# GNN megakernel: the guard that chooses between the windowed and general edge paths, where the output bias is added, the count-building loop on ScalarE, and line layout

A Trainium2 kernel in raw Bass, reviewed for correctness before it was run.

## The reference

~~~python
import numpy as np
import jax
import jax.numpy as jnp
def _softmax(x, axis=-1):
    return jax.nn.softmax(x, axis=axis)
def _gelu(x):
    return jax.nn.gelu(x, approximate=True)
def _silu(x):
    return jax.nn.silu(x)
def _sigmoid(x):
    return jax.nn.sigmoid(x)
def _layernorm(x, axis=-1, eps=1e-05):
    m = jnp.mean(x, axis=axis, keepdims=True)
    v = jnp.var(x, axis=axis, keepdims=True)
    return (x - m) / jnp.sqrt(v + eps)
def _scatter_add(tgt, idx, src, axis=0):
    return tgt.at[idx].add(src)
def _segment_sum(src, seg, n):
    return jax.ops.segment_sum(src, seg, n)
kernel_name = 'mk_gnn_resnorm_d2_gnn_r32_9633d2'
def setup_inputs(seed: int=0):
    np.random.seed(seed)
    _w = jnp.asarray
    def _rec_inputs():
        import jax
        import jax.numpy as jnp
        _gk = jax.random.key(seed)
        x = 0.0001712 + 1 * jax.random.normal(jax.random.fold_in(_gk, 1), (3125, 16), jnp.float32)
        src = jax.random.randint(jax.random.fold_in(_gk, 2), (100000,), 0, 3125, jnp.int32)
        dst = jax.random.randint(jax.random.fold_in(_gk, 3), (100000,), 0, 3125, jnp.int32)
        _o = jnp.argsort(dst, stable=True)
        src = src[_o]
        dst = dst[_o]
        return (x, src, dst)
    x, src, dst = _rec_inputs()
    def _L0_gnn_setup():
        import jax, jax.numpy as jnp
        import numpy as np
        STALK_DIM = 16
        N_NODES = 50000
        N_EDGES = 12500
        HIDDEN = 64
        key = jax.random.key(seed)
        k1, k2, k3, k4 = jax.random.split(key, 4)
        d = STALK_DIM
        x = jax.random.normal(k1, (N_NODES, d), dtype=jnp.float32)
        edge_index = jax.random.randint(k2, (2, N_EDGES), 0, N_NODES, dtype=jnp.int64)
        W1 = jax.random.normal(k3, (HIDDEN, 2 * d), dtype=jnp.float32) * (1.0 / np.sqrt(2 * d))
        b1 = jnp.zeros((HIDDEN,), dtype=jnp.float32)
        W2 = jax.random.normal(k4, (d, HIDDEN), dtype=jnp.float32) * (1.0 / np.sqrt(HIDDEN))
        b2 = jnp.zeros((d,), dtype=jnp.float32)
        return {'x': x, 'edge_index': edge_index, 'W1': W1, 'b1': b1, 'W2': W2, 'b2': b2}
    _L0_gnn_all = _L0_gnn_setup()
    _L0_gnn_in = {k: v for k, v in _L0_gnn_all.items() if k in ('W1', 'b1', 'W2', 'b2')}
    del _L0_gnn_all
    def _L1_gnn_setup():
        import jax, jax.numpy as jnp
        import numpy as np
        BN_EPS = 1e-05
        def gcn_conv(x, edge_index, W, b, num_nodes):
            src, dst = (edge_index[0], edge_index[1])
            loop = jnp.arange(num_nodes, dtype=edge_index.dtype)
            src_f = jnp.concatenate([src, loop])
            dst_f = jnp.concatenate([dst, loop])
            deg = jax.ops.segment_sum(jnp.ones_like(dst_f, dtype=x.dtype), dst_f, num_segments=num_nodes)
            dinv = jnp.where(deg > 0, jax.lax.rsqrt(deg), 0.0)
            norm = dinv[src_f] * dinv[dst_f]
            h = x @ W
            msg = h[src_f] * norm[:, None]
            out = jax.ops.segment_sum(msg, dst_f, num_segments=num_nodes)
            return out + b
        key = jax.random.key(seed)
        k = jax.random.split(key, 6)
        N, E, D, H = (3125, 62500, 16, 32)
        x = jax.random.normal(k[0], (N, D), dtype=jnp.float32)
        edge_index = jax.random.randint(k[1], (2, E), 0, N, dtype=jnp.int64)
        W1 = jax.random.normal(k[2], (D, H), dtype=jnp.float32) / np.sqrt(D)
        b1 = jnp.zeros((H,), dtype=jnp.float32)
        gamma = jnp.ones((H,), dtype=jnp.float32)
        beta = jnp.zeros((H,), dtype=jnp.float32)
        W2 = jax.random.normal(k[3], (H, D), dtype=jnp.float32) / np.sqrt(H)
        b2 = jnp.zeros((D,), dtype=jnp.float32)
        return {'x': x, 'edge_index': edge_index, 'W1': W1, 'b1': b1, 'gamma': gamma, 'beta': beta, 'W2': W2, 'b2': b2, 'num_nodes': N}
    _L1_gnn_all = _L1_gnn_setup()
    _L1_gnn_in = {k: v for k, v in _L1_gnn_all.items() if k in ('W1', 'b1', 'gamma', 'beta', 'W2', 'b2')}
    del _L1_gnn_all
    return {'x': x, 'src': src, 'dst': dst, 'L0_gnn_W1': _L0_gnn_in['W1'], 'L0_gnn_b1': _L0_gnn_in['b1'], 'L0_gnn_W2': _L0_gnn_in['W2'], 'L0_gnn_b2': _L0_gnn_in['b2'], 'L1_gnn_W1': _L1_gnn_in['W1'], 'L1_gnn_b1': _L1_gnn_in['b1'], 'L1_gnn_gamma': _L1_gnn_in['gamma'], 'L1_gnn_beta': _L1_gnn_in['beta'], 'L1_gnn_W2': _L1_gnn_in['W2'], 'L1_gnn_b2': _L1_gnn_in['b2']}
def reference(x, src, dst, L0_gnn_W1, L0_gnn_b1, L0_gnn_W2, L0_gnn_b2, L1_gnn_W1, L1_gnn_b1, L1_gnn_gamma, L1_gnn_beta, L1_gnn_W2, L1_gnn_b2):
    import jax
    import jax.numpy as jnp
    def _L0_gnn_ref(x, edge_index, W1, b1, W2, b2):
        import jax, jax.numpy as jnp
        import numpy as np
        STALK_DIM = 16
        N_NODES = 50000
        N_EDGES = 12500
        HIDDEN = 64
        d = x.shape[1]
        n = x.shape[0]
        src, dst = (edge_index[0], edge_index[1])
        xs, xd = (x[src], x[dst])
        def reflection(a, b):
            h = jax.nn.relu(jnp.concatenate([a, b], axis=1) @ W1.T + b1)
            return h @ W2.T + b2
        def householder(v):
            vn = v / jnp.maximum(jnp.linalg.norm(v, axis=1, keepdims=True), 1e-12)
            return jnp.eye(d, dtype=v.dtype)[None] - 2.0 * vn[:, :, None] * vn[:, None, :]
        F_s = householder(reflection(xs, xd))
        F_d = householder(reflection(xd, xs))
        L_sd = -jnp.einsum('eki,ekj->eij', F_s, F_d)
        ones_e = jnp.ones(src.shape[0], dtype=x.dtype)
        deg = jnp.zeros(n, dtype=x.dtype).at[src].add(ones_e).at[dst].add(ones_e)
        deg_inv_sqrt = 1.0 / jnp.sqrt(jnp.maximum(deg, 1e-05))
        coef = deg_inv_sqrt[src] * deg_inv_sqrt[dst]
        msg_s = coef[:, None] * jnp.einsum('eij,ej->ei', L_sd, xd)
        msg_d = coef[:, None] * jnp.einsum('eji,ej->ei', L_sd, xs)
        out = x - jnp.zeros_like(x).at[src].add(msg_s) - jnp.zeros_like(x).at[dst].add(msg_d)
        return jax.nn.relu(out)
    def _L1_gnn_ref(x, edge_index, W1, b1, gamma, beta, W2, b2, num_nodes):
        import jax, jax.numpy as jnp
        import numpy as np
        BN_EPS = 1e-05
        def gcn_conv(x, edge_index, W, b, num_nodes):
            src, dst = (edge_index[0], edge_index[1])
            loop = jnp.arange(num_nodes, dtype=edge_index.dtype)
            src_f = jnp.concatenate([src, loop])
            dst_f = jnp.concatenate([dst, loop])
            deg = jax.ops.segment_sum(jnp.ones_like(dst_f, dtype=x.dtype), dst_f, num_segments=num_nodes)
            dinv = jnp.where(deg > 0, jax.lax.rsqrt(deg), 0.0)
            norm = dinv[src_f] * dinv[dst_f]
            h = x @ W
            msg = h[src_f] * norm[:, None]
            out = jax.ops.segment_sum(msg, dst_f, num_segments=num_nodes)
            return out + b
        h = gcn_conv(x, edge_index, W1, b1, num_nodes)
        mean = jnp.mean(h, axis=0)
        var = jnp.var(h, axis=0)
        h = (h - mean) * jax.lax.rsqrt(var + BN_EPS) * gamma + beta
        h = jax.nn.relu(h)
        out = gcn_conv(h, edge_index, W2, b2, num_nodes)
        return out
    edge_index = jnp.stack([src, dst])
    x = _layernorm(x + _L0_gnn_ref(x, edge_index, L0_gnn_W1, L0_gnn_b1, L0_gnn_W2, L0_gnn_b2), axis=-1)
    x = _layernorm(x + _L1_gnn_ref(x, edge_index, L1_gnn_W1, L1_gnn_b1, L1_gnn_gamma, L1_gnn_beta, L1_gnn_W2, L1_gnn_b2, 3125), axis=-1)
    return x
_drawn_inputs = setup_inputs
def setup_inputs(seed=0):
    import zlib
    import numpy as np
    out = dict(_drawn_inputs(seed))
    spreads = {'L0_gnn_b1': (0.0, 0.8),
     'L0_gnn_b2': (0.0, 0.556),
     'L1_gnn_b1': (0.0, 0.8),
     'L1_gnn_gamma': (1.0, 0.2),
     'L1_gnn_beta': (0.0, 0.1),
     'L1_gnn_b2': (0.0, 0.1)}
    factors = {}
    for name, (base, spread) in spreads.items():
        noise = np.random.default_rng([zlib.crc32(name.encode()), seed]).standard_normal(out[name].shape)
        drawn = base * np.exp(spread * noise) if base else spread * noise
        out[name] = jnp.asarray(drawn.astype(out[name].dtype))
    for name, factor in factors.items():
        out[name] = (out[name] * factor).astype(out[name].dtype)
    return out
~~~

## The kernel before

This version passed the check below.

Parts that the change does not touch are left out, as marked.

~~~python
import concourse.bass as bass
from concourse import mybir
from contextlib import ExitStack
import math
F32 = mybir.dt.float32
BF16 = mybir.dt.bfloat16
F16 = mybir.dt.float16
I32 = mybir.dt.int32
ALU = mybir.AluOpType
ACT = mybir.ActivationFunctionType
AX = mybir.AxisListType
SP = mybir.EngineType.SP
DVE = mybir.EngineType.DVE
P = 128
N_NODES = 3125
N_EDGES = 100000
D = 16
HID0 = 64
HID1 = 32
LO = 8
NB = -(-(N_NODES + 1) // LO)
NT = -(-NB // P)
TAIL = NB - (NT - 1) * P
PAD = N_NODES
QLO = 64
NQ = -(-(NB * LO) // QLO)
G = 4
NCH = -(-N_EDGES // (P * G)) * G
NG = NCH // G
RT = -(-NCH // P)
HG = 28
LN_EPS = 1e-5
WG = 32
WH = 14
NH = 2 * NG
LANES = 128
NHI = -(-NB * LO // LANES)
NKEY = NHI * WH
NIOTA = max(NB, NKEY)
HALVES = 16
POOLS_HALVES = (1, 3, 5)
AHEAD = 3
NA = NB * LO + WH
NBLK = 7
BLK = -(-NB * LO // NBLK)
WROW = 2 * HID0 + D
SPLIT = 3
PIECE_PARTS = (0, 1, 2, 2, 2, 2, 0, 1)
PIECE_WEIGHTS = (1, 1, 1, 0, 2, 3, 0, 0)
PIECES = len(PIECE_PARTS)
KDST = SPLIT * WG
KLAST = 2 * D
YS = PIECES * D // 2
FROW = YS + D
NPAIR = NG // 2
SLOTS = 4
TURNS = NPAIR // SLOTS
GP = 2
FRING = 16
MAX_COUNT = 256
BASES_ARE_NODES = "a base is the smallest destination of its edges, made even, or zero: a node's number"
KR = (N_NODES - (NT - 1) * P * LO) // LO
def gnn(nc, x, src, dst, w0_in, b0_in, w0_out, b0_out, w1, b1, gamma, beta, w2, b2, consts, out):
    with ExitStack() as ctx:
        def sb(name, shape, dt=F32):
            return ctx.enter_context(nc.sbuf_tensor(name, shape, dt))
        def sem(name):
            return ctx.enter_context(nc.semaphore(name))
# ... lines 69 to 83 left out
        viol = sb("viol", [P, 8])
        flag = sb("flag", [1, 2], I32)
        g_base = sb("g_base", [P, GP + NG], I32)
        h_base = sb("h_base", [P, NH], I32)
# ... lines 88 to 124 left out
        def esb(name, shape, dt=F32):
            size = (2 if dt in (BF16, F16) else 4) * math.prod(shape[1:])
            words[stage] = words.get(stage, 0) + -(-size // 64) * 16
            return stage.enter_context(nc.sbuf_tensor(name, shape, dt))
# ... lines 129 to 182 left out
        RING = 4
# ... lines 184 to 212 left out
        hist_d = nc.dram_tensor("hist_d", (2, NQ * QLO), F32, kind="Internal").ap()
        table = [nc.dram_tensor(f"table{k}", (NB * LO, w), F32, kind="Internal").ap()
                 for k, w in enumerate((2 * D, D, D))]
        f_table = nc.dram_tensor("f_table", (NB * LO, FROW), F32, kind="Internal").ap()
        w_rows = nc.dram_tensor("w_rows", (SPLIT, NB * LO + WG, WROW), BF16, kind="Internal").ap()
        dst_d = nc.dram_tensor("dst_d", (NCH * P,), BF16, kind="Internal").ap()
        g_base_d = nc.dram_tensor("g_base_d", (NG,), I32, kind="Internal").ap()
        h_base_d = nc.dram_tensor("h_base_d", (NH,), I32, kind="Internal").ap()
        banks = [ctx.enter_context(nc.psum_tensor(f"bank{i}", [P, 512], F32)) for i in range(8)]
# ... lines 222 to 335 left out
        PROJ_OUT = 16 * (2 * SPLIT + 1)
        block = ctx.enter_context(nc.Block())
        @block.sync
        def _(sync):
# ... lines 340 to 377 left out
            nc.sync.dma_start(g_base[:, GP:], g_base_d.unsqueeze(0).to_broadcast([P, NG])).then_inc(base_in, 16)
            nc.sync.dma_start(h_base[:, :], h_base_d.unsqueeze(0).to_broadcast([P, NH])).then_inc(base_in, 16)
            sync.wait_ge(rel_ready, 1)
            nc.sync.dma_start(dst_d.rearrange("(p e) -> p e", p=NG // 2),
# ... lines 382 to 395 left out
            for r in range(4):
                for j, vec in enumerate((b1, gamma, beta)):
                    load(bn_vec[r * HID1:(r + 1) * HID1, j:j + 1], vec.unsqueeze(1))
            load(bias_out[:, :], b2.unsqueeze(0).to_broadcast([P, D]))
            sync.wait_ge(hist_sb, 1)
            nc.sync.dma_start(hist_d.rearrange("s (p q) -> p s q", q=QLO), hist[:, :, :]).then_inc(hist_out, 16)
            sync.wait_ge(hist_out, 16)
            for s in range(2):
                nc.sync.dma_start(cnt[:, s, 0:NT - 1, :],
                                  hist_d[s, 0:m].rearrange("(t b a) -> b t a", b=P, a=LO)).then_inc(hist_in, 16)
                nc.sync.dma_start(cnt[0:KR, s, NT - 1, :],
                                  hist_d[s, m:m + KR * LO].rearrange("(b a) -> b a", a=LO)).then_inc(hist_in, 16)
                nc.sync.dma_start(cnt[KR:KR + 1, s, NT - 1, 0:left],
                                  hist_d[s, m + KR * LO:N_NODES].rearrange("(b a) -> b a", b=1)).then_inc(hist_in, 16)
            def store_table(k, tile):
                sync.wait_ge(tab_ready[k], 1 if k else 2)
                nc.sync.dma_start(table[k][0:m, :].rearrange("(t b a) f -> b t (a f)", b=P, a=LO),
                                  tile[:, 0:NT - 1, :]).then_inc(tab_out[k], 16)
                nc.sync.dma_start(table[k][m:NB * LO, :].rearrange("(b a) f -> b (a f)", a=LO),
                                  tile[0:TAIL, NT - 1, :]).then_inc(tab_out[k], 16)
            sync.wait_ge(xp_ready, 6)
            sync.wait_ge(tab_ready[0], 1)
            ft = f_tab[:, :, :].rearrange("p (t a) f -> p t (a f)", a=LO)
            nc.sync.dma_start(f_table[0:m, :].rearrange("(t b a) f -> b t (a f)", b=P, a=LO), ft[:, 0:NT - 1, :]).then_inc(f_tab_out, 16)
            nc.sync.dma_start(f_table[m:NB * LO, :].rearrange("(b a) f -> b (a f)", a=LO), ft[0:TAIL, NT - 1, :]).then_inc(f_tab_out, 16)
            sync.wait_ge(proj_sb, 1)
            for k in range(SPLIT):
                wt = w_table[:, k, :, :].rearrange("p (t a) f -> p t (a f)", a=LO)
                nc.sync.dma_start(w_rows[k, 0:m, :].rearrange("(t b a) f -> b t (a f)", b=P, a=LO), wt[:, 0:NT - 1, :]).then_inc(proj_out, 16)
                nc.sync.dma_start(w_rows[k, m:NB * LO, :].rearrange("(b a) f -> b (a f)", a=LO), wt[0:TAIL, NT - 1, :]).then_inc(proj_out, 16)
            nc.sync.dma_start(w_rows[:, NB * LO:NB * LO + WG, :].rearrange("k n f -> n k f"),
                              no_rows[:, :].unsqueeze(1).to_broadcast([WG, SPLIT, WROW])).then_inc(proj_out, 16)
            sync.wait_ge(proj_out, PROJ_OUT)
            sync.wait_ge(rel_out, 16)
            sync.wait_ge(flag_ready, 1)
            fast = sync.value_load(flag[0:1, 0:1], min_val=0, max_val=1)
            with sync.If(fast > 0):
                def windows(i, slots):
                    n = 2 * len(slots)
                    _, bases = nc.values_load_multi_w_load_instructions(
                        g_base[0:1, bass.ds(i * (2 * SLOTS) + GP, n)], engines=(SP,), min_val=0, max_val=NB * LO - 1,
                        skip_runtime_bounds_check_because=BASES_ARE_NODES)
                    for q in range(n):
                        sync.wait_ge(f_front, i * (2 * SLOTS) + q + 1)
                        sync.nop(nofuse=True)
                        nc.sync.dma_start(f_win[0:KDST, q, :], w_rows[:, bass.ds(bases[q], WG), :]).then_inc(f_in[q], 16)
                        nc.sync.dma_start(f_dst[0:KDST, q, :],
                                          dst_d[bass.ds(i * (2 * SLOTS * G * P) + q * G * P, G * P)].unsqueeze(0)
                                          .to_broadcast([KDST, G * P])).then_inc(f_in[q], 16)
                with sync.Fori(0, TURNS) as i:
                    windows(i, range(SLOTS))
                windows(TURNS, range(NPAIR - TURNS * SLOTS))
# ... lines 448 to 458 left out
            nc.sync.dma_start(out[0:m, :].rearrange("(t b a) f -> b t (a f)", b=P, a=LO),
                              s_n[:, 0:(NT - 1) * LO, :].rearrange("p (t a) f -> p t (a f)", a=LO)).then_inc(stored, 16)
            nc.sync.dma_start(out[m:m + KR * LO, :].rearrange("(b a) f -> b (a f)", a=LO),
                              s_n[0:KR, (NT - 1) * LO:NT * LO, :].rearrange("p a f -> p (a f)")).then_inc(stored, 16)
            nc.sync.dma_start(out[m + KR * LO:N_NODES, :].rearrange("(b a) f -> b (a f)", b=1),
                              s_n[KR:KR + 1, (NT - 1) * LO:(NT - 1) * LO + left, :]
                              .rearrange("p a f -> p (a f)")).then_inc(stored, 16)
            sync.wait_ge(stored, 48)
        @block.gpsimd
        def _(pool):
            for tile in (x_n, w_proj, cnt, w_hid, w_ref, w1_diag, w2_diag):
                ins = nc.gpsimd.memset(tile[tuple(slice(None) for _ in tile.shape)], 0.0)
            ins.then_inc(padded_pool, 1)
            pool.wait_ge(nodes_in, n_loads[nodes_in])
            pool.wait_ge(padded, 2)
            pieces = f_tab[:, :, 0:YS].bitcast(BF16)
            nc.gpsimd.tensor_copy(pieces[:, :, 0:D], x_n[:, :, :]).then_inc(xp_ready, 1)
            pool.wait_ge(xp_ready, 1)
            nc.gpsimd.tensor_tensor(xp_rest[:, :, :], x_n[:, :, :], pieces[:, :, 0:D], ALU.subtract).then_inc(xp_ready, 1)
            pool.wait_ge(xp_ready, 2)
            nc.gpsimd.tensor_copy(pieces[:, :, D:2 * D], xp_rest[:, :, :]).then_inc(xp_ready, 1)
            pool.wait_ge(xp_ready, 3)
            nc.gpsimd.tensor_tensor(pieces[:, :, 2 * D:3 * D], xp_rest[:, :, :], pieces[:, :, D:2 * D], ALU.subtract).then_inc(xp_ready, 1)
            pool.wait_ge(xp_ready, 4)
            nc.gpsimd.tensor_copy(pieces[:, :, 3 * D:6 * D].rearrange("p n (k f) -> p n k f", f=D),
                                  pieces[:, :, 2 * D:3 * D].unsqueeze(2).to_broadcast([P, NT * LO, 3, D])).then_inc(xp_ready, 1)
            nc.gpsimd.tensor_copy(pieces[:, :, 6 * D:8 * D], pieces[:, :, 0:2 * D]).then_inc(xp_ready, 1)
            part_t = w_table[:, :, :, 0:2 * HID0]
            pool.wait_ge(win_w, 2 * NT)
            for t in range(NT):
                w = min(P, NB - t * P)
                k = slice(t * LO, (t + 1) * LO)
                nc.gpsimd.tensor_tensor(w_proj_f[0:w, k, :], w_proj_f[0:w, k, :], part_t[0:w, 0, k, :], ALU.subtract).then_inc(pool_step, 1)
                pool.wait_ge(pool_step, 3 * t + 1)
                nc.gpsimd.tensor_copy(part_t[0:w, 1, k, :], w_proj_f[0:w, k, :]).then_inc(pool_step, 1)
                pool.wait_ge(pool_step, 3 * t + 2)
                nc.gpsimd.tensor_tensor(part_t[0:w, 2, k, :], w_proj_f[0:w, k, :], part_t[0:w, 1, k, :], ALU.subtract).then_inc(pool_step, 1)
            pool.wait_ge(pool_step, 3 * NT)
            nc.gpsimd.memset(no_rows[:, :], 0.0)
            nc.gpsimd.memset(counts_f[:, table_words:words_end], 0.0).then_inc(parts_ready, 1)
            pool.wait_ge(parts, 1)
            pool.wait_ge(f_tab_out, 32)
            pool.wait_ge(flag_ready, 1)
            fast = pool.value_load(flag[0:1, 0:1], min_val=0, max_val=1)
            with pool.If(fast > 0):
                for _ in range(SLOTS):
                    pool.sem_inc(f_free, 1)
                def gather(i, m):
                    j = i * SLOTS + m
                    pool.wait_ge(f_free, j + 1)
                    nc.gpsimd.tensor_copy(f_stage[:, m, :], node_i[:, 0, bass.ds(j * (2 * G), 2 * G)]).then_inc(f_staged, 1)
                    pool.wait_ge(f_staged, j + 1)
                    pool.nop(nofuse=True)
                    for c in range(2 * G):
                        nc.gpsimd.indirect_dma_start(
                            out=f_rows[:, m, c, 0:FROW], out_offset=None, in_=f_table,
                            in_offset=bass.IndirectOffsetOnAxis(ap=f_stage[:, m, c:c + 1], axis=0)
                        ).then_inc(f_gath[m], 16)
                with pool.Fori(0, TURNS) as i:
                    for m in range(SLOTS):
                        gather(i, m)
# ... lines 520 to 522 left out
                pool.wait_ge(dst_added, 1)
                nc.gpsimd.memset(counts_f[:, shares[0][0]:shares[0][1]], 0.0).then_inc(zeroed, 1)
                for _ in range(8):
                    pool.sem_inc(c_lo, 1)
                with pool.Fori(0, NH // 8) as i:
                    pool.wait_ge(c_lo, i * 8 + 8)
                    pool.nop(nofuse=True)
                    nc.gpsimd.tensor_copy(lo_stage[:, :], lo_f[:, bass.ds(i * 16, 16)]).then_inc(c_los, 1)
                    pool.wait_ge(c_los, i + 1)
                    pool.nop(nofuse=True)
                    for r in range(8):
                        pool.wait_ge(c_ps, i * 8 + r + 1)
                        pool.nop(nofuse=True)
                        for c in range(1 + (r in POOLS_HALVES)):
                            ins = nc.gpsimd.tensor_scalar(oh_lo[:, r, c, :], iota_k[:, 0:LANES],
                                                          lo_stage[:, 2 * r + c:2 * r + c + 1], None, ALU.is_equal)
                        ins.then_inc(c_lo, 1)
            with pool.Else():
                pool.wait_ge(proj_out, PROJ_OUT)
                pool.wait_ge(tab_out[0], 32)
                for u in range(2):
# ... lines 544 to 576 left out
        def _(act):
# ... lines 578 to 585 left out
            for t in range(NT):
                w = min(P, NB - t * P)
                for h in range(2):
# ... lines 589 to 591 left out
                    nc.scalar.activation(w_table[0:w, 0, k:k + 4, 0:2 * HID0], ps, ACT.Copy)
                    nc.scalar.activation(w_proj_f[0:w, k:k + 4, :], ps, ACT.Copy).then_inc(win_w, 1)
            act.wait_ge(deg_ready, 1)
            nc.scalar.activation(dinv[:, :, :], dinv[:, :, :], ACT.Sqrt).then_inc(deg_root, 1)
            act.wait_ge(loaded, n_loads[loaded])
            act.wait_ge(flag_ready, 1)
            act.wait_ge(proj_out, PROJ_OUT)
            act.wait_ge(f_tab_out, 32)
            fast = act.value_load(flag[0:1, 0:1], min_val=0, max_val=1)
            def clear_counts(k):
# ... lines 602 to 611 left out
            def fast_front(i, m, ahead=True):
                j, w = i * SLOTS + m, m % 2
                for gg in range(2):
                    act.wait_ge(f_pre, j * 2 + gg + 1)
                    nc.scalar.activation(f_hid[:, gg, :], p_hid[gg][:, :], ACT.Relu,
                                         bias=bias_hid[:, 0:1]).then_inc(f_relu, 1)
                if ahead:
# ... lines 619 to 625 left out
            with act.If(fast > 0):
                rows_out(0, 0)
                with act.Fori(0, TURNS) as i:
                    for m in range(SLOTS):
                        fast_front(i, m)
                for m in range(NPAIR - TURNS * SLOTS):
                    fast_front(TURNS, m, TURNS * SLOTS + m + 1 < NPAIR)
                act.wait_ge(acc_ready[3], 1)
                act.wait_ge(dst_added, 1)
                clear_counts(1)
            with act.Else():
                act.wait_ge(tab_out[0], 32)
                with act.Fori(0, NG // 2) as i:
                    front(i + 1, 0)
                    front(i + 1, 1)
            def root(k):
                act.wait_ge(root_in[k], 1)
                nc.scalar.activation(st[:, 2, :], st[:, 2, :], ACT.Sqrt).then_inc(root_out[k], 1)
            def build_counts():
                clear_counts(2)
                def counts_out(i):
                    for r in range(8):
                        act.wait_ge(c_ps, i * 8 + r + 9)
                        act.nop(nofuse=True)
                        act.wait_ge(c_added, i * 8 + r + 1)
                        nc.scalar.activation(cnt_stage[:, r % 4, :], banks[r][:, 0:NKEY], ACT.Copy).then_inc(c_sb, 1)
                with act.Fori(0, NH // 8) as i:
                    counts_out(i)
            def product(k):
                with act.If(fast > 0):
                    if k == 0:
                        build_counts()
                    for blk in range(1, NBLK, 2):
                        act.wait_ge(sp_ps[k], blk + 1)
                        nc.scalar.activation(agg3[:, blk * BLK:(blk + 1) * BLK], banks[blk][0:3 * D, 0:BLK],
                                             ACT.Copy).then_inc(sp_act[k], 1)
            root(0)
            product(0)
            act.wait_ge(root_in[1], 1)
            nc.scalar.activation(bn[:, 3:4], bn[:, 3:4], ACT.Sqrt).then_inc(root_out[1], 1)
            act.wait_ge(bn_ready, 1)
            for h in range(2):
                nc.scalar.activation(h_al[:, h, :], hc_al[:, h, :], ACT.Relu, scale=bn[:, 5:6],
                                     bias=bn_vec[:, 2:3]).then_inc(relu_ready, 1)
            product(1)
            root(2)
        @block.vector
        def _(vec):
# ... lines 674 to 683 left out
            V = nc.vector
# ... lines 685 to 689 left out
            cover(((zeros, 0.0), (ones3, 1.0), (g_base, 0), (f_win, 0.0), (viol, 0.0), (tab, 0.0), (f_tab, 0.0),
                   (s_n, 0.0))).then_inc(padded, 1)
            vec.wait_ge(padded, 2)
            vec.wait_ge(idx_in, n_loads[idx_in])
# ... lines 694 to 712 left out
            V.tensor_tensor(rel_rows[0:halves, :, :], dr, g_base_f[0:halves, :].unsqueeze(2).to_broadcast([halves, 2, G * P]),
                            ALU.subtract).then_inc(rel_ready, 1)
            vec.wait_ge(idx_cols, 1)
            for s in range(2):
# ... lines 717 to 756 left out
            step(V.tensor_tensor(dst_rel[:, :].rearrange("p (h c) -> p h c", c=2),
                                 node_i[:, 1, :].rearrange("p (h c) -> p h c", c=2),
                                 h_base[:, :].unsqueeze(2).to_broadcast([P, NH, 2]), ALU.subtract))
            step(V.scalar_tensor_tensor(key_f[:, :], part_i[:, 0, :], float(WH), dst_rel[:, :], ALU.mult, ALU.add))
            V.tensor_tensor(dst_rel[:, :].rearrange("p (g c) -> p g c", c=G),
                            node_i[:, 1, :].rearrange("p (g c) -> p g c", c=G),
                            g_base[:, GP:].unsqueeze(2).to_broadcast([P, NG, G]), ALU.subtract)
            V.tensor_copy(iota_h[:, :], iota_k[:, 0:NKEY]).then_inc(parts, 1)
            vec.wait_ge(hist_in, 96)
            c2 = cnt[:, :, :, :].rearrange("p s t a -> p s (t a)")
            step(V.tensor_reduce(viol[:, 6:7], c2[:, 1, :], AX.X, ALU.max))
            step(V.tensor_scalar(viol[:, 6:7], viol[:, 6:7], MAX_COUNT + 0.5, None, ALU.is_ge))
            V.tensor_reduce(viol[:, 7:8], viol[:, 0:7], AX.X, ALU.add).then_inc(viol_ready, 1)
            step(V.tensor_tensor(dinv[:, 0, :], c2[:, 0, :], c2[:, 1, :], ALU.add))
            V.tensor_scalar(dinv[:, 0, :], dinv[:, 0, :], 1e-5, None, ALU.max)
            V.tensor_scalar(dinv[:, 1, :], c2[:, 1, :], 1.0, None, ALU.add).then_inc(deg_ready, 1)
            vec.wait_ge(deg_root, 1)
            step(V.reciprocal(dinv[:, :, :], dinv[:, :, :]))
            d0 = dinv[:, 0, :].unsqueeze(2).to_broadcast([P, NT * LO, D])
            d1 = dinv[:, 1, :].unsqueeze(2).to_broadcast([P, NT * LO, D])
            y_f = f_tab[:, :, YS:FROW]
            V.tensor_tensor(y_f, x_n[:, :, :], d0, ALU.mult).then_inc(tab_ready[0], 1)
            vec.wait_ge(tab_ready[0], 1)
            part_y = w_table[:, :, :, 2 * HID0:]
            step(V.tensor_copy(part_y[:, 0, :, :], y_f))
            step(V.tensor_tensor(x_rest[:, :, :], y_f, part_y[:, 0, :, :], ALU.subtract))
            step(V.tensor_copy(part_y[:, 1, :, :], x_rest[:, :, :]))
            vec.wait_ge(parts_ready, 1)
            V.tensor_tensor(part_y[:, 2, :, :], x_rest[:, :, :], part_y[:, 1, :, :], ALU.subtract).then_inc(proj_sb, 1)
            tabv = tab[:, :, :, :].rearrange("p t a f -> p (t a) f")
            V.tensor_copy(tabv[:, :, 0:D], x_n[:, :, :])
            V.tensor_copy(tabv[:, :, D:2 * D], y_f).then_inc(tab_ready[0], 1)
            vec.wait_ge(viol_sum, 1)
            V.tensor_scalar(flag[0:1, 0:1], p_hid[0][0:1, 0:1], -1.0, None, ALU.is_le).then_inc(flag_ready, 1)
            vec.wait_ge(flag_ready, 1)
            vec.wait_ge(loaded, n_loads[loaded])
            step(V.tensor_copy(bias_parts[:, 0, :], bias_f[:, :]))
            step(V.tensor_tensor(bias_rest[:, :], bias_f[:, :], bias_parts[:, 0, :], ALU.subtract))
            step(V.tensor_copy(bias_parts[:, 1, :], bias_rest[:, :]))
            step(V.tensor_tensor(bias_parts[:, 2, :], bias_rest[:, :], bias_parts[:, 1, :], ALU.subtract))
            step(V.tensor_scalar(bias_parts[:, 0, :], bias_parts[:, 0, :], ident[0:3, 0:1], None, ALU.mult))
            for r in (1, 2):
                step(V.scalar_tensor_tensor(bias_parts[:, 0, :], bias_parts[:, r, :], ident[0:3, r:r + 1], bias_parts[:, 0, :], ALU.mult, ALU.add))
            V.tensor_copy(bias3[:, :].rearrange("p (c f) -> p c f", f=D),
                          bias_parts[:, 0, :].unsqueeze(1).to_broadcast([3, 4 * G, D])).then_inc(w_ready, 1)
            vec.wait_ge(proj_out, PROJ_OUT)
            vec.wait_ge(f_tab_out, 32)
            fast = vec.value_load(flag[0:1, 0:1], min_val=0, max_val=1)
            def bcast(t):
                return t.unsqueeze(2).to_broadcast([P, G * 2, D])
            def reflect(n, u, at):
                vec.wait_ge(ref_ready, 2 * n + u - 1)
                ins = V.tensor_tensor(v[:, :, :], p_ref[u][:, 0:G * 2 * D].rearrange("p (c f) -> p c f", f=D),
                                      bias_rep[:, 0:2 * G, :], ALU.add)
                ins.then_inc(v_taken, 1)
                vec.wait_ge(v_taken, 2 * n + u + 1)
                step(V.tensor_tensor(prod[:, :, :], v[:, :, :], v[:, :, :], ALU.mult), at, dve_general)
                step(V.tensor_reduce(n2[:, :], prod[:, :, :], AX.X, ALU.add), at, dve_general)
                step(V.tensor_scalar(n2[:, :], n2[:, :], 1e-24, 0.5, ALU.max, ALU.mult), at, dve_general)
                step(V.reciprocal(cc[:, :], n2[:, :]), at, dve_general)
                vec.wait_ge(gathered[u], n * (16 * 2 * G))
                y = g_xy[:, u, :, :, D:2 * D].rearrange("p c s f -> p (c s) f")
                step(V.tensor_tensor(prod[:, :, :], v[:, :, :], y, ALU.mult), at, dve_general)
                step(V.tensor_reduce(dots[:, :], prod[:, :, :], AX.X, ALU.add), at, dve_general)
                step(V.tensor_tensor(dots[:, :], dots[:, :], cc[:, :], ALU.mult), at, dve_general)
                step(V.tensor_tensor(prod[:, :, :], v[:, :, :], bcast(dots[:, :]), ALU.mult), at, dve_general)
                for s in range(2):
                    ins = V.tensor_tensor(z[:, :, 1 - s, :], g_xy[:, u, :, s, D:2 * D],
                                          prod[:, :, :].rearrange("p (c s) f -> p c s f", s=2)[:, :, s, :], ALU.subtract)
                ins.then_inc(g_free_dve, 1)
                vec.wait_ge(g_free_dve, 2 * n + u + 1)
                zz = z[:, :, :, :].rearrange("p c s f -> p (c s) f")
                step(V.tensor_tensor(prod[:, :, :], v[:, :, :], zz, ALU.mult), at, dve_general)
                step(V.tensor_reduce(dots[:, :], prod[:, :, :], AX.X, ALU.add), at, dve_general)
                step(V.tensor_tensor(dots[:, :], dots[:, :], cc[:, :], ALU.mult), at, dve_general)
                step(V.tensor_tensor(prod[:, :, :], v[:, :, :], bcast(dots[:, :]), ALU.mult), at, dve_general)
# ... lines 833 to 856 left out
            def add_window(j, w, gg, base):
                vec.wait_ge(f_wadd, j * 2 + gg + 1)
                k = 2 * (1 - w) + gg
                V.tensor_tensor(acc_dst[:, bass.ds(base, WG)], acc_dst[:, bass.ds(base, WG)],
                                misc[0:D, k * WG:(k + 1) * WG], ALU.add).then_inc(f_wadd, 1)
            def src_one_hot(j, m, c):
                vec.wait_ge(f_ohu, j * (2 * G) + c + 1)
                V.tensor_scalar(f_ohb[:, (m * 2 * G + c) % FRING, :], iota_b, b_f[:, 0, bass.ds(j * (2 * G) + c, 1)], None,
                                ALU.is_equal).then_inc(f_oh, 1)
            def fast_pair(i, m, ahead, bases, at):
# ... lines 867 to 870 left out
                vec.wait_ge(f_sqr, j * 2 + 2)
                V.tensor_reduce(f_n2[:, :], f_sq[:, w, :, :], AX.X, ALU.add).then_inc(f_sqd, 1)
                src_one_hot(j, m, 0)
                vec.wait_ge(f_sqd, j + 3)
# ... lines 875 to 896 left out
                V.tensor_tensor(f_z[:, :, 1, :], f_rows[:, m, :, YS:YS + D], prod2[:, :, 0, :], ALU.subtract)
                V.tensor_tensor(f_z[:, :, 0, :], f_rows[:, m, :, YS + D:YS + 2 * D], prod2[:, :, 1, :], ALU.subtract).then_inc(f_free, 1)
                src_one_hot(j, m, 4)
                vec.wait_ge(f_free, j + SLOTS + 1)
# ... lines 901 to 943 left out
            def half_add(first, r, base):
# ... lines 945 to 947 left out
                V.tensor_tensor(counts[:, :, bass.ds(base, WH)], counts[:, :, bass.ds(base, WH)],
                                cnt_stage[:, r % 4, :].rearrange("p (h d) -> p h d", d=WH), ALU.add).then_inc(c_added, 1)
            def nodes_from(bank, on):
                w = (NT - 1) * LO
# ... lines 952 to 959 left out
            FSP = 9
            SPG = 13
            with vec.If(fast > 0):
# ... lines 963 to 992 left out
                V.tensor_tensor(s_n[0:TAIL, w:w + LO, :], s_n[0:TAIL, w:w + LO, :],
                                p_ref[0][0:TAIL, w * D:(w + LO) * D].rearrange("p (c f) -> p c f", f=D),
                                ALU.add).then_inc(dst_added, 1)
                vec.wait_ge(dst_added, 1)
            with vec.Else():
# ... lines 998 to 1013 left out
            def layer_norm(k, to, last=None):
# ... lines 1015 to 1018 left out
                step(V.tensor_reduce(st[:, 0, :], t_n[:, :, :], AX.X, ALU.add))
                V.tensor_scalar(st[:, 2, :], st[:, 0, :], 1.0 / D, LN_EPS, ALU.mult, ALU.add).then_inc(root_in[k], 1)
                vec.wait_ge(root_out[k], 1)
                step(V.reciprocal(st[:, 3, :], st[:, 2, :]))
# ... lines 1023 to 1033 left out
            V.memset(y_hl, 0.0)
            V.tensor_tensor(y_n[:, :, :], x1_n[:, :, :], d1, ALU.mult).then_inc(tab_ready[1], 1)
            vec.wait_ge(tab_ready[1], 1)
            def aggregate(k):
# ... lines 1038 to 1068 left out
            def product(k):
# ... lines 1070 to 1074 left out
                step(V.tensor_copy(y3[:, :, 1, :], r_hl[:, :, :]), on=dve_fast)
                V.tensor_tensor(y3[:, :, 2, :], r_hl[:, :, :], y3[:, :, 1, :], ALU.subtract).then_inc(y3_ready[k], 1)
                for blk in range(0, NBLK, 2):
                    vec.wait_ge(sp_ps[k], blk + 1)
# ... lines 1079 to 1087 left out
            sum_over_edges(0)
            step(V.tensor_tensor(s_n[:, :, :], s_n[:, :, :], y_n[:, :, :], ALU.add))
            V.tensor_tensor(s_n[:, :, :], s_n[:, :, :], d1, ALU.mult).then_inc(agg_ready, 1)
            vec.wait_ge(al_ready[3], 1)
            V.tensor_copy(al[:, :], misc[:, 0:NB]).then_inc(al_ready[4], 1)
            vec.wait_ge(h_ready, 1)
            for h in range(2):
                ins = V.tensor_scalar(h_al[:, h, :], banks[1 + h][:, 0:NB], bn_vec[:, 0:1], None, ALU.add)
            step(ins)
            def zero_padding(t):
# ... lines 1098 to 1103 left out
            hcf = hc_al[:, :, :].rearrange("p h b -> p (h b)")
            V.tensor_reduce(bn[:, 0:1], hf, AX.X, ALU.add).then_inc(sum_in[0], 1)
            vec.wait_ge(sum_out[0], 1)
            step(V.tensor_scalar(bn[:, 1:2], p_hid[0][:, 0:1], 1.0 / N_NODES, None, ALU.mult))
            step(V.tensor_scalar(hcf, hf, bn[:, 1:2], None, ALU.subtract))
            zero_padding(hc_al)
            step(V.tensor_tensor(hf, hcf, hcf, ALU.mult))
            V.tensor_reduce(bn[:, 2:3], hf, AX.X, ALU.add).then_inc(sum_in[1], 1)
            vec.wait_ge(sum_out[1], 1)
            V.tensor_scalar(bn[:, 3:4], p_hid[1][:, 0:1], 1.0 / N_NODES, LN_EPS, ALU.mult, ALU.add).then_inc(root_in[1], 1)
            vec.wait_ge(root_out[1], 1)
            step(V.reciprocal(bn[:, 4:5], bn[:, 3:4]))
            V.tensor_tensor(bn[:, 5:6], bn[:, 4:5], bn_vec[:, 1:2], ALU.mult).then_inc(bn_ready, 1)
            vec.wait_ge(u_ready, 1)
            V.tensor_copy(al[:, :], misc[:, 0:NB]).then_inc(u_sb, 1)
            vec.wait_ge(nl_ready[3], 1)
            w = (NT - 1) * LO
            V.tensor_tensor(y_n[:, 0:w, :], p_ref[0][:, 0:w * D].rearrange("p (c f) -> p c f", f=D), d1[:, 0:w, :], ALU.mult)
            V.tensor_tensor(y_n[0:TAIL, w:w + LO, :], p_ref[0][0:TAIL, w * D:(w + LO) * D].rearrange("p (c f) -> p c f", f=D),
                            d1[0:TAIL, w:w + LO, :], ALU.mult).then_inc(tab_ready[2], 1)
            vec.wait_ge(tab_ready[2], 1)
            sum_over_edges(1)
            step(V.tensor_tensor(s_n[:, :, :], s_n[:, :, :], y_n[:, :, :], ALU.add))
            step(V.tensor_tensor(s_n[:, :, :], s_n[:, :, :], d1, ALU.mult))
            step(V.tensor_tensor(s_n[:, :, :], s_n[:, :, :],
                                 bias_out[:, :].unsqueeze(1).to_broadcast([P, NT * LO, D]), ALU.add))
            step(V.tensor_tensor(s_n[:, :, :], s_n[:, :, :], x1_n[:, :, :], ALU.add))
            layer_norm(2, s_n, out_ready)
        @block.tensor
        def _(pe):
            M = nc.tensor.matmul
            pe.wait_ge(idx_rows, 1)
            for s in range(2):
                for t in range(RT):
                    r = min(P, NCH - t * P)
                    ins = nc.tensor.transpose(banks[1 + 2 * s + t // 4][:, (t % 4) * P:(t % 4) * P + r],
                                              rows_f[0:r, s, t, :], ident[0:r, 0:r])
            ins.then_inc(idx_cols, 1)
            pe.wait_ge(nodes_in, n_loads[nodes_in])
            for t in range(NT):
                w = min(P, NB - t * P)
                ins = nc.tensor.transpose(misc[:, t * P:t * P + w],
                                          x_n[0:w, t * LO:(t + 1) * LO, :].rearrange("p a f -> p (a f)"), ident[0:w, 0:w])
            ins.then_inc(xa_ps, 1)
# ... lines 1148 to 1157 left out
            for s in range(2):
                pe.sem_inc(hist_used[s], 1)
            with pe.Fori(0, NCH // HG) as i:
                for s in range(2):
                    pe.wait_ge(oh_hist[s], i + 1)
# ... lines 1163 to 1168 left out
            pe.wait_ge(viol_ready, 1)
            M(p_hid[0][0:1, 0:1], viol[:, 7:8], ones_col, start=True, stop=True).then_inc(viol_sum, 1)
            def turn(i, m):
                slot, time = m % SLOTS, i + m // SLOTS
# ... lines 1173 to 1180 left out
            def fast_front(i, m, ahead=True):
                j, w, slot = i * SLOTS + m, m % 2, m % SLOTS
                for gg in range(2):
# ... lines 1184 to 1186 left out
                    M(p_hid[gg][:, :], w_all[:, :], f_xT[:, gg, :], start=True, stop=False)
                    M(p_hid[gg][:, :], f_win[:, q, 0:2 * HID0], f_ohT[:, q, :], start=False, stop=True).then_inc(f_pre, 1)
                pe.wait_ge(f_done, j + 1)
                for gg in range(2):
# ... lines 1191 to 1227 left out
            def front(n, u):
# ... lines 1229 to 1234 left out
                pe.wait_ge(x_ready, 2 * n + u - 1)
                M(p_hid[u][:, :], w_hid[:, :], xT[:, u, :], start=True, stop=True).then_inc(pre_ready, 1)
                pe.wait_ge(v_taken, 2 * n + u - 1)
                pe.wait_ge(hid_ready, 2 * n + u - 1)
# ... lines 1239 to 1255 left out
            def to_tiles(bank, src_t, done):
# ... lines 1257 to 1259 left out
                ins.then_inc(done, 1)
            pe.wait_ge(flag_ready, 1)
            fast = pe.value_load(flag[0:1, 0:1], min_val=0, max_val=1)
            with pe.If(fast > 0):
# ... lines 1264 to 1345 left out
            def product(k):
# ... lines 1347 to 1349 left out
                if k == 0:
                    pe.wait_ge(c_added, NH + 4)
                for blk in range(NBLK):
                    for hi in range(NHI):
# ... lines 1354 to 1383 left out
            for k, col in ((0, 0), (1, 2)):
                pe.wait_ge(sum_in[k], 1)
                M(p_hid[k][:, 0:1], same_unit, bn[:, col:col + 1], start=True, stop=True).then_inc(sum_out[k], 1)
            pe.wait_ge(relu_ready, 2)
            for h in range(2):
# ... lines 1389 to 1393 left out
def kernel(**inputs):
# ... lines 1395 to 1400 left out
    shape_consts = _np.concatenate([
        _np.eye(P), lane[:, None] % HID1 == lane[None, :] % HID1, lane[:, None] % 32,
        lane[:, None] % D == _np.arange(D)[None, :],
        _np.array(PIECE_WEIGHTS)[lane // D][:, None] == _np.arange(SPLIT)[None, :], _np.tile(_np.arange(NIOTA), (P, 1)),
# ... lines 1405 to 1414 left out
    for name, a in given.items():
        a = _np.ascontiguousarray(a)
        arrays[f"in_{name}"] = a
        args.append(nc.dram_tensor(f"in_{name}", a.shape, _mybir.dt.from_np(a.dtype), kind="ExternalInput").ap())
    args.append(nc.dram_tensor("out_0", (N_NODES, D), F32, kind="ExternalOutput").ap())
# ... lines 1420 to 1423 left out
~~~

## The change

The kernel computes a check value from the sorted edge list and takes a windowed edge path when every group fits its windows, falling back to a general gather path otherwise. This version sets the guard so that a violation sum of zero selects the windowed path. It folds the second layer's output bias into the residual `x1_n` before the edge sum, which takes one vector operation off the tail. The rest inlines a helper in `build_counts`, moves the constant `AHEAD` and wraps long lines.

~~~diff
--- before.py
+++ after.py
@@ -37,10 +37,10 @@
 NHI = -(-NB * LO // LANES)
 NKEY = NHI * WH
 NIOTA = max(NB, NKEY)
 HALVES = 16
+AHEAD = 3
 POOLS_HALVES = (1, 3, 5)
-AHEAD = 3
 NA = NB * LO + WH
 NBLK = 7
 BLK = -(-NB * LO // NBLK)
 WROW = 2 * HID0 + D
@@ -415,15 +415,19 @@
                                   tile[0:TAIL, NT - 1, :]).then_inc(tab_out[k], 16)
             sync.wait_ge(xp_ready, 6)
             sync.wait_ge(tab_ready[0], 1)
             ft = f_tab[:, :, :].rearrange("p (t a) f -> p t (a f)", a=LO)
-            nc.sync.dma_start(f_table[0:m, :].rearrange("(t b a) f -> b t (a f)", b=P, a=LO), ft[:, 0:NT - 1, :]).then_inc(f_tab_out, 16)
-            nc.sync.dma_start(f_table[m:NB * LO, :].rearrange("(b a) f -> b (a f)", a=LO), ft[0:TAIL, NT - 1, :]).then_inc(f_tab_out, 16)
+            nc.sync.dma_start(f_table[0:m, :].rearrange("(t b a) f -> b t (a f)", b=P, a=LO),
+                              ft[:, 0:NT - 1, :]).then_inc(f_tab_out, 16)
+            nc.sync.dma_start(f_table[m:NB * LO, :].rearrange("(b a) f -> b (a f)", a=LO),
+                              ft[0:TAIL, NT - 1, :]).then_inc(f_tab_out, 16)
             sync.wait_ge(proj_sb, 1)
             for k in range(SPLIT):
                 wt = w_table[:, k, :, :].rearrange("p (t a) f -> p t (a f)", a=LO)
-                nc.sync.dma_start(w_rows[k, 0:m, :].rearrange("(t b a) f -> b t (a f)", b=P, a=LO), wt[:, 0:NT - 1, :]).then_inc(proj_out, 16)
-                nc.sync.dma_start(w_rows[k, m:NB * LO, :].rearrange("(b a) f -> b (a f)", a=LO), wt[0:TAIL, NT - 1, :]).then_inc(proj_out, 16)
+                nc.sync.dma_start(w_rows[k, 0:m, :].rearrange("(t b a) f -> b t (a f)", b=P, a=LO),
+                                  wt[:, 0:NT - 1, :]).then_inc(proj_out, 16)
+                nc.sync.dma_start(w_rows[k, m:NB * LO, :].rearrange("(b a) f -> b (a f)", a=LO),
+                                  wt[0:TAIL, NT - 1, :]).then_inc(proj_out, 16)
             nc.sync.dma_start(w_rows[:, NB * LO:NB * LO + WG, :].rearrange("k n f -> n k f"),
                               no_rows[:, :].unsqueeze(1).to_broadcast([WG, SPLIT, WROW])).then_inc(proj_out, 16)
             sync.wait_ge(proj_out, PROJ_OUT)
             sync.wait_ge(rel_out, 16)
@@ -477,9 +481,10 @@
             nc.gpsimd.tensor_tensor(xp_rest[:, :, :], x_n[:, :, :], pieces[:, :, 0:D], ALU.subtract).then_inc(xp_ready, 1)
             pool.wait_ge(xp_ready, 2)
             nc.gpsimd.tensor_copy(pieces[:, :, D:2 * D], xp_rest[:, :, :]).then_inc(xp_ready, 1)
             pool.wait_ge(xp_ready, 3)
-            nc.gpsimd.tensor_tensor(pieces[:, :, 2 * D:3 * D], xp_rest[:, :, :], pieces[:, :, D:2 * D], ALU.subtract).then_inc(xp_ready, 1)
+            nc.gpsimd.tensor_tensor(pieces[:, :, 2 * D:3 * D], xp_rest[:, :, :], pieces[:, :, D:2 * D],
+                                    ALU.subtract).then_inc(xp_ready, 1)
             pool.wait_ge(xp_ready, 4)
             nc.gpsimd.tensor_copy(pieces[:, :, 3 * D:6 * D].rearrange("p n (k f) -> p n k f", f=D),
                                   pieces[:, :, 2 * D:3 * D].unsqueeze(2).to_broadcast([P, NT * LO, 3, D])).then_inc(xp_ready, 1)
             nc.gpsimd.tensor_copy(pieces[:, :, 6 * D:8 * D], pieces[:, :, 0:2 * D]).then_inc(xp_ready, 1)
@@ -487,13 +492,15 @@
             pool.wait_ge(win_w, 2 * NT)
             for t in range(NT):
                 w = min(P, NB - t * P)
                 k = slice(t * LO, (t + 1) * LO)
-                nc.gpsimd.tensor_tensor(w_proj_f[0:w, k, :], w_proj_f[0:w, k, :], part_t[0:w, 0, k, :], ALU.subtract).then_inc(pool_step, 1)
+                nc.gpsimd.tensor_tensor(w_proj_f[0:w, k, :], w_proj_f[0:w, k, :], part_t[0:w, 0, k, :],
+                                        ALU.subtract).then_inc(pool_step, 1)
                 pool.wait_ge(pool_step, 3 * t + 1)
                 nc.gpsimd.tensor_copy(part_t[0:w, 1, k, :], w_proj_f[0:w, k, :]).then_inc(pool_step, 1)
                 pool.wait_ge(pool_step, 3 * t + 2)
-                nc.gpsimd.tensor_tensor(part_t[0:w, 2, k, :], w_proj_f[0:w, k, :], part_t[0:w, 1, k, :], ALU.subtract).then_inc(pool_step, 1)
+                nc.gpsimd.tensor_tensor(part_t[0:w, 2, k, :], w_proj_f[0:w, k, :], part_t[0:w, 1, k, :],
+                                        ALU.subtract).then_inc(pool_step, 1)
             pool.wait_ge(pool_step, 3 * NT)
             nc.gpsimd.memset(no_rows[:, :], 0.0)
             nc.gpsimd.memset(counts_f[:, table_words:words_end], 0.0).then_inc(parts_ready, 1)
             pool.wait_ge(parts, 1)
@@ -642,16 +649,14 @@
                 act.wait_ge(root_in[k], 1)
                 nc.scalar.activation(st[:, 2, :], st[:, 2, :], ACT.Sqrt).then_inc(root_out[k], 1)
             def build_counts():
                 clear_counts(2)
-                def counts_out(i):
+                with act.Fori(0, NH // 8) as i:
                     for r in range(8):
                         act.wait_ge(c_ps, i * 8 + r + 9)
                         act.nop(nofuse=True)
                         act.wait_ge(c_added, i * 8 + r + 1)
                         nc.scalar.activation(cnt_stage[:, r % 4, :], banks[r][:, 0:NKEY], ACT.Copy).then_inc(c_sb, 1)
-                with act.Fori(0, NH // 8) as i:
-                    counts_out(i)
             def product(k):
                 with act.If(fast > 0):
                     if k == 0:
                         build_counts()
@@ -786,9 +791,9 @@
             tabv = tab[:, :, :, :].rearrange("p t a f -> p (t a) f")
             V.tensor_copy(tabv[:, :, 0:D], x_n[:, :, :])
             V.tensor_copy(tabv[:, :, D:2 * D], y_f).then_inc(tab_ready[0], 1)
             vec.wait_ge(viol_sum, 1)
-            V.tensor_scalar(flag[0:1, 0:1], p_hid[0][0:1, 0:1], -1.0, None, ALU.is_le).then_inc(flag_ready, 1)
+            V.tensor_scalar(flag[0:1, 0:1], p_hid[0][0:1, 0:1], 0.5, None, ALU.is_le).then_inc(flag_ready, 1)
             vec.wait_ge(flag_ready, 1)
             vec.wait_ge(loaded, n_loads[loaded])
             step(V.tensor_copy(bias_parts[:, 0, :], bias_f[:, :]))
             step(V.tensor_tensor(bias_rest[:, :], bias_f[:, :], bias_parts[:, 0, :], ALU.subtract))
@@ -1121,13 +1126,13 @@
             V.tensor_tensor(y_n[:, 0:w, :], p_ref[0][:, 0:w * D].rearrange("p (c f) -> p c f", f=D), d1[:, 0:w, :], ALU.mult)
             V.tensor_tensor(y_n[0:TAIL, w:w + LO, :], p_ref[0][0:TAIL, w * D:(w + LO) * D].rearrange("p (c f) -> p c f", f=D),
                             d1[0:TAIL, w:w + LO, :], ALU.mult).then_inc(tab_ready[2], 1)
             vec.wait_ge(tab_ready[2], 1)
+            step(V.tensor_tensor(x1_n[:, :, :], x1_n[:, :, :],
+                                 bias_out[:, :].unsqueeze(1).to_broadcast([P, NT * LO, D]), ALU.add))
             sum_over_edges(1)
             step(V.tensor_tensor(s_n[:, :, :], s_n[:, :, :], y_n[:, :, :], ALU.add))
             step(V.tensor_tensor(s_n[:, :, :], s_n[:, :, :], d1, ALU.mult))
-            step(V.tensor_tensor(s_n[:, :, :], s_n[:, :, :],
-                                 bias_out[:, :].unsqueeze(1).to_broadcast([P, NT * LO, D]), ALU.add))
             step(V.tensor_tensor(s_n[:, :, :], s_n[:, :, :], x1_n[:, :, :], ALU.add))
             layer_norm(2, s_n, out_ready)
         @block.tensor
         def _(pe):
~~~

## The check

The check is the build for the chip, then a run in the instruction-level simulator with its race detector on. The run must end, and the outputs must be finite and agree with the reference within bounds. The ways it can end:

A. it passes
B. a data race: two accesses to the same memory (SBUF, PSUM or DRAM) that nothing orders, a PSUM bank conflict among them
C. a semaphore race: a wait that different increments can meet, or an increment or clear that is not ordered with a wait and can change what the wait sees
D. deadlock or hang: instructions wait on each other for ever, whether the build finds the cycle, the simulator stops, or the run times out
E. NaN or inf turns up in an output or on the way
F. wrong values: finite, but they differ from the reference by more than the check allows
G. a read of memory that was never written or still holds another tile's data, or an access out of bounds
H. the build refuses the kernel: no space, an operand or instruction that the hardware rules do not allow, or a check of the builder such as low-precision accumulation
I. the chip stops the program with an error

## The review, before the run

**What changes at run time.** `viol[:, 0:7]` holds violation indicators, and `viol[:, 7:8]` is their row sum. With `-1.0 … ALU.is_le` the flag could never be 1, so the earlier pass covered only the `Else` branches. With `0.5`, a zero sum takes every `If(fast > 0)` branch on all five engines. That dormant path deserves the least trust.

**Does the data qualify?** The mean degree is 32.
- A 512-edge group spans about 16 nodes against `WG = 32`.
- A 256-edge half spans about 8 or 9 nodes against `WH = 14`, even with an even base.
- The in-degree limit is 256, and `cnt` is loaded only for nodes below 3125, so the padding count does not trip it.

The fast path will run. If a violation did occur, the kernel would take the branch that already passed.

**Trip counts.** `NCH = 784`, `NG = 196`, `NPAIR = 98` and `TURNS = 24`, with two tail pairs. `NH = 392`, so `NH // 8 = 49` leaves no remainder. The `lo_f` slice `ds(i * 16, 16)` ends at 784.

**Gather ring.**
- Pool seeds `f_free` with 4 and waits for `j + 1`. DVE adds one per pair after its last visible read of `f_rows`. Pair `j` therefore needs pair `j - 4` finished, which matches `SLOTS`.
- The same wait covers reuse of `f_stage`, since a finished pair implies its gathers landed.
- Pool's seeds precede its waits in program order, so mixing them with DVE's increments is harmless.

**Windows on SP.** The waits `f_front >= i*8 + q + 1` are one per group, and each slot has its own `f_in[q]`. `w_rows` has `NB*LO + WG` rows, so a base up to `NB*LO - 1` stays in bounds. The extra rows come from `no_rows` and are counted in `PROJ_OUT = 112`, which is seven DMAs of 16.

**Counts.**
- ACT waits for `c_ps >= h + 9`. Pool waits for `c_ps >= h + 1`, which fits an initial credit of 8.
- ACT waits for `c_added >= h + 1` before writing `cnt_stage[:, r % 4]`. With the 4 credits implied by PE's `NH + 4`, half `h` needs half `h - 4` added. That is exact for four slots.
- Pool's `c_lo >= i*8 + 8` needs the previous iteration's Pool-built one-hots finished before `lo_stage` is rewritten.
- Replacing `counts_out(i)` by the loop body emits the same instructions.

**Bias move.**
- `x1_n += bias_out` runs on DVE after the visible DVE read that forms layer-1 `y_n`. No other engine is seen to read `x1_n`; the stores after `tab_ready[1]` and `tab_ready[2]` take table tiles.
- `bias_out` is covered by DVE's earlier `vec.wait_ge(loaded, n_loads[loaded])`.
- The addition is wrapped in `step`, so the later read is ordered.
- The algebra is unchanged: `(agg + y)*d1 + (x1 + b)`. Only rounding order differs.

**Step counters across branches.** Branch-local steps use `dve_fast` or `dve_general`. A plain `step` left only in the fast branch would have broken the earlier slow run. The opposite mistake, in the hidden part of the `Else`, would appear only now. The visible `reflect` steps name `dve_general` throughout.

**Memory reuse.** `counts_f` is zeroed in shares, with Pool and ACT waiting on `dst_added`. Pool's early memset starts at `table_words`. Overlap with fast-stage buffers depends on hidden allocation lines. The visible `words[stage]` bookkeeping is built to prevent it.

**Numerics.** Windows carry three bf16 pieces of the fp32 projections and of `y`, so precision is near fp32. Counts up to 256 are exact in bf16, and the 352 padding edges also give a bf16-exact count, in a row that is never output.

**Open risk.** Much of PE's and DVE's fast body is not shown, so a race or a bank conflict there cannot be ruled out. Every visible count agrees between producer and consumer. The old constant reads like a forced run of the fallback.

A 0.79, B 0.06, C 0.02, D 0.03, E 0.01, F 0.06, G 0.02, H 0.005, I 0.005.

Forecast: A

## The result

The version passed the check.

## Which parts matter

Each of these was run through the same check:

- the change without its part at lines 419 to 425 (from `nc.sync.dma_start(f_table[0:m, :].rearrange("(t b a) f -> b t (a f)", `) of the kernel before: passed the check
- the change without its part at lines 481 to 491 (from `nc.gpsimd.tensor_tensor(pieces[:, :, 2 * D:3 * D], xp_rest[:, :, :], p`) of the kernel before: passed the check
- the change without its part at lines 495 to 646 (from `nc.gpsimd.tensor_tensor(part_t[0:w, 2, k, :], w_proj_f[0:w, k, :], par`) of the kernel before: deadlocked ("DeadlockException: Deadlock detected! / simulate(): machine quiescent with 12 timeline(s) still parked — deadlock: /   core 0 I-1152: parked on SemWait { wait: SyncWait { sync_type: semaphore, id: 249, ant_name: Some("sp_ps0"), wait_mode: sem_ge_imm, wait_value: Some(2), wait_reg: None }, receive_overhead_ns: 8 }")

## Why

**The guard.** `V.tensor_scalar(flag[0:1, 0:1], p_hid[0][0:1, 0:1], 0.5, None, ALU.is_le)` gives 1 when the violation sum is at most 0.5. The deadlocked leave-out run shows that the check's inputs meet this.

The deadlocked run kept the 0.5 and parked on `sp_ps0` with `wait_value: Some(2)`. ScalarE's `act.wait_ge(sp_ps[k], blk + 1)` asks for 2 at `blk = 1`, under `with act.If(fast > 0)`. VectorE steps through even `blk` values and asks for 1, 3, 5 and 7. So the windowed branch is what the passing version runs.

No run settles which branch the version before took. A sum of indicators cannot fall below -1, so the general branch is the likely one, but six `viol` columns are filled in lines left out.

**The count loop.** The change turns `def counts_out(i):` into `with act.Fori(0, NH // 8) as i:` at line 646 and removes the old loop and its call at lines 652 and 653. The two edits belong together.

The part left out in the deadlocked run ends at line 646. That run restores the `def`, but the call stays removed, so the body is defined and never run. The line wrap at 495 restored with it has no effect.

In code order, ScalarE then goes from `clear_counts(2)` straight to its wait for `sp_ps[0]` to reach 2. TensorE must first pass `pe.wait_ge(c_added, NH + 4)`, which is 396, before any product block. The only printed `c_sb` increments, and the only printed writes of `cnt_stage`, are in the loop that never ran. VectorE's `half_add` reads `cnt_stage` and holds the only printed increment of `c_added`; its own waits are in lines left out. So ScalarE waits for TensorE, which lacks the additions that depend on ScalarE's copies. TensorE may be parked earlier, in lines left out; only one of the 12 parked timelines is printed.

With the whole change the loop runs 49 trips of 8, which is `NH = 392` copies. The wait `act.wait_ge(c_added, i * 8 + r + 1)`, with the four extra implied by `NH + 4`, holds each write of `cnt_stage[:, r % 4, :]` until the add four halves earlier. With that threshold down by one, this wait by itself would no longer cover the add four halves earlier (not run).

**The gather ring.** Pool seeds `f_free` with four and waits for `j + 1`. VectorE adds one on the last printed read of `f_rows` and then waits for `j + SLOTS + 1`, which is four seeds plus `j + 1` releases. A fifth seed would let Pool refill a slot still being read (not run).

**The bias.** `x1_n` is changed after `y_n` has been formed from it on the same engine and before the residual add. Both additions are wrapped in `step`. The printed wait that would cover `bias_out` is `vec.wait_ge(loaded, n_loads[loaded])`; the `load` helper is in lines left out. The sum is regrouped from `(s + b) + x1` to `s + (x1 + b)`, which changes rounding only. Placed before layer 1's `y_n`, the add would have sent the bias through the aggregation (not run).

**Layout.** The runs without the parts at 419 to 425 and 481 to 491 passed, as line wraps should. The guard and the bias move have no leave-out run of their own. Ordering inside the windowed bodies that are left out rests on the pass alone.

## On a chip

The pass does not show how far the `ACT.Sqrt` results behind `dinv` and the norms on a chip lie from the simulator's: the Trainium skill's "ScalarE: Activation LUTs" page gives sqrt a loose table budget and a measured error well inside it. The race detector passed the PSUM accesses; the skill's "PSUM — Partial Sum Buffer" page says a bank collision on a chip raises an error, and no chip run is shown.

## The review in hindsight

The forecast was right. Two steps decided it: recognising that the guard now starts the windowed path, and counting that path's credits against its waits. The deadlocked run confirms "The fast path will run", since its only effective difference from the passing version is in `build_counts`, which is called only there. The step "Replacing `counts_out(i)` by the loop body emits the same instructions" was also right: the `def` and its call change together, and restoring the `def` alone stopped the kernel.

Two steps were looser than they read. "If a violation did occur, the kernel would take the branch that already passed" overlooks that the moved bias add runs whichever branch is taken, so that combination had not been checked. That "the stores after `tab_ready[1]` and `tab_ready[2]` take table tiles" was stated as seen, although the calls are in lines left out. `store_table` as printed shows only a `tile` argument.

## What to carry to other kernels

When a change moves a guard's threshold, work out which branch the check's data takes, and count the increments and waits of the newly entered branch as if it were new code. When a helper is inlined or split out, treat its definition and its call as one edit: here, restoring only the definition removed 392 copies and ended in a deadlock whose printed wait was on another semaphore, further down. Read such a wait's value against each engine's loop to find the engine and branch it belongs to.
